# A change to a kernel

A Trainium2 kernel in raw Bass. Each change is traced through the code before it is run; then its result is given, and at the end why.

## The inputs

From the reference program:

~~~python
kernel_name = 'mk_conv_seq_d2_conv_nchw1024_62cbb2'
~~~

The reference program's inputs, by name, type and shape:

~~~text
x: float32 [64, 1024, 14, 14]
L0_conv_w1: float32 [256, 1024, 1, 1]
L0_conv_b1: float32 [256]
L0_conv_g1: float32 [256]
L0_conv_be1: float32 [256]
L0_conv_w2: float32 [256, 256, 3, 3]
L0_conv_b2: float32 [256]
L0_conv_g2: float32 [256]
L0_conv_be2: float32 [256]
L0_conv_w3: float32 [1024, 256, 1, 1]
L0_conv_b3: float32 [1024]
L0_conv_g3: float32 [1024]
L0_conv_be3: float32 [1024]
L0_conv_residual_scale: float32 [1]
L1_conv_w1: float32 [64, 128, 144]
L1_conv_b1: float32 [8192]
L1_conv_w2: float32 [64, 16, 128]
L1_conv_b2: float32 [1024]
~~~

## The kernel

This version passes the check below. Parts that the changes do not touch are left out, as marked.

~~~python
from contextlib import ExitStack
import numpy as np
import concourse.bass as bass
from concourse import mybir
F32 = mybir.dt.float32
F32R = mybir.dt.float32r
ACT = mybir.ActivationFunctionType
ALU = mybir.AluOpType
P = 128
N_IMG, C_IN, H, W = 64, 1024, 14, 14
C_MID = 256
PAIRS = N_IMG // 2
COLS = 2 * H * W
T = N_IMG * H * W
PAD = 2 * (H + 2) * (W + 2)
KT = C_IN // P
MT = C_MID // P
BODIES = PAIRS // 2
TAPS = [(r, c) for r in (-1, 0, 1) for c in (-1, 0, 1)]
BN_EPS = 1e-5
GROUPS, GC, HID = 64, 16, 128
SHIFTS = [(0, 0)] + [t for t in TAPS if t != (0, 0)]
PASSES = 4
WPP = GROUPS // PASSES
WT = 3
OCT = 8
LAG = 6
BANKS = 4
HB = 8
QUARTER = P // 4
W_STAGES = (0, 2, 6, 10, 14)
W_STEPS = W_STAGES[-1]
def group_of(k):
    return pow(9, -1, GROUPS) * k % GROUPS
def shift_of(k, tile):
    s = (9 * group_of(k) * GC) // C_IN
    return s + 1 if tile and k // OCT + 1 == KT else s
PARAMS = {}
_at = 0
for _name, _n in (("b1", MT), ("g1", MT), ("be1", MT), ("b2", MT), ("g2", MT), ("be2", MT),
                  ("b3", KT), ("g3", KT), ("be3", KT), ("rs", 1), ("hid_b", GROUPS), ("out_b", KT)):
    PARAMS[_name] = (_at, _at + _n)
    _at += _n
N_PARAMS = _at
def build(nc, x, w1, w2, w3, wmain, wside, wout_a, wout_b, params, out):
    y3 = nc.dram_tensor("y3_spill", [C_IN, T], F32).ap()
    x_t = x.rearrange("(t p) n -> p t n", p=P)
    y3_t = y3.rearrange("(t p) n -> p t n", p=P)
    out_t = out.rearrange("(t p) n -> p t n", p=P)
    with ExitStack() as ctx:
        par = ctx.enter_context(nc.sbuf_tensor("par", [P, N_PARAMS], F32))
        coef = ctx.enter_context(nc.sbuf_tensor("coef", [P, KT, 2], F32))
        mv = ctx.enter_context(nc.sbuf_tensor("mv", [P, KT, 2], F32))
        tmp = ctx.enter_context(nc.sbuf_tensor("tmp", [P, 4, KT], F32))
        sp = ctx.enter_context(nc.sbuf_tensor("sp", [P, 8], F32))
        par_in = ctx.enter_context(nc.semaphore("par_in"))
        def pv(name):
            a, b = PARAMS[name]
            return par[:, a:b]
        with ExitStack() as mid:
            y = mid.enter_context(nc.sbuf_tensor("y", [P, MT, T], F32))
            stats = mid.enter_context(nc.sbuf_tensor("stats", [P, MT, PAIRS, 6], F32))
            conv1(nc, x_t, w1, y, stats, par, params, par_in, pv, sp)
            conv2(nc, w2, y, stats, mv, tmp, coef, pv)
            conv3(nc, w3, y, stats, mv, tmp, coef, pv, y3_t)
        layer1(nc, x, x_t, y3, y3_t, out_t, wmain, wside, wout_a, wout_b, mv, tmp, coef, pv, sp)
def split(nc, dve, hi, lo, v, done, count):
    nc.vector.tensor_copy(hi, v).then_inc(done, 1)
    dve.wait_ge(done, count + 1)
    nc.vector.tensor_tensor(lo, v, hi.bitcast(F32), ALU.subtract).then_inc(done, 1)
    return count + 2
def bn_coefficients(nc, dve, step, count, scale, shift, mv, tmp, b, g, be, n, sqrt_in, sqrt_out, by=None):
    def then(ins):
        nonlocal count
        count += 1
        ins.then_inc(step, 1)
        dve.wait_ge(step, count)
    mean, var = mv[:, 0:n, 0], mv[:, 0:n, 1]
    v, r, e, m = (tmp[:, i, 0:n] for i in range(4))
    then(nc.vector.tensor_tensor(m, mean, b, ALU.add))
    nc.vector.tensor_scalar(v, var, BN_EPS, None, ALU.add).then_inc(sqrt_in, 1)
    dve.wait_ge(sqrt_out, 1)
    then(nc.vector.reciprocal(r, r))
    then(nc.vector.tensor_tensor(e, v, r, ALU.mult))
    then(nc.vector.tensor_tensor(e, e, r, ALU.mult))
    then(nc.vector.tensor_scalar(e, e, -0.5, 1.5, ALU.mult, ALU.add))
    then(nc.vector.tensor_tensor(r, r, e, ALU.mult))
    then(nc.vector.tensor_tensor(scale, r, g, ALU.mult))
    then(nc.vector.tensor_tensor(m, b, m, ALU.subtract))
    then(nc.vector.tensor_tensor(m, m, scale, ALU.mult))
    then(nc.vector.tensor_tensor(shift, m, be, ALU.add))
    if by is not None:
        then(nc.vector.tensor_scalar(scale, scale, by, None, ALU.mult))
        then(nc.vector.tensor_scalar(shift, shift, by, None, ALU.mult))
    return count
# ... lines 96 to 99 left out
def conv1(nc, x_t, w1, y, stats, par, params, par_in, pv, sp):
    with ExitStack() as c:
        sb = lambda name, shape, dt: c.enter_context(nc.sbuf_tensor(name, shape, dt))
        sem = lambda name: c.enter_context(nc.semaphore(name))
# ... lines 104 to 109 left out
        ps = c.enter_context(nc.psum_tensor("a_ps", [P, 4, 512], F32))
# ... lines 111 to 118 left out
        def _(sync):
            sync.dma_start(w_f[:, :, :], w1.rearrange("(t p) m -> p t m", p=P)).then_inc(w_in, 16)
            def load(n, s):
                sync.dma_start(x_f[:, s, :, :], x_t[:, :, bass.ds(n * COLS, COLS)]).then_inc(x_in[s], 16)
            for s in range(2):
                load(s, s)
            sync.dma_start(par[:, :], params).then_inc(par_in, 16)
            def body(i, last):
                for s in range(2):
                    if not last:
                        sync.wait_ge(lo_done, i * 2 + s + 1)
                        load(i * 2 + s + 2, s)
            over_bodies(sync, body)
            sync.wait_ge(par_in, 16)
        @block.scalar
        def _(act):
            def hi(s, uses):
                act.wait_ge(x_in[s], uses * 16)
                nc.scalar.activation(x_hi[:, s, :, :], x_f[:, s, :, :], ACT.Copy).then_inc(hi_done, 1)
            for s in range(2):
                hi(s, 1)
            softplus_act(nc, act, sp, sp_step, sp_exp, sp_ln)
            def body(i, last):
                for s in range(2):
                    for m in range(MT):
                        act.wait_ge(conv_done, i * 4 + 2 * s + m + 1)
                        nc.scalar.activation(y[:, m, bass.ds((i * 2 + s) * COLS, COLS)], ps[:, 2 * s + m, 0:COLS],
                                             ACT.Copy).then_inc(y_done, 1)
                    if not last:
                        hi(s, i + 2)
            over_bodies(act, body)
        @block.vector
        def _(dve):
            dve.wait_ge(w_in, 16)
            split(nc, dve, w_hi[:, :, :], w_lo[:, :, :], w_f[:, :, :], w_split, 0)
            def lo(s, n):
                dve.wait_ge(hi_done, n + 1)
                nc.vector.tensor_tensor(x_lo[:, s, :, :], x_f[:, s, :, :], x_hi[:, s, :, :].bitcast(F32),
                                        ALU.subtract).then_inc(lo_done, 1)
            for s in range(2):
                lo(s, s)
            dve.wait_ge(par_in, 16)
            softplus_dve(nc, dve, sp, pv("rs"), sp_step, sp_exp, sp_ln)
            def body(i, last):
                for s in range(2):
                    for m in range(MT):
                        dve.wait_ge(y_done, i * 4 + 2 * s + m + 1)
                        nc.vector.bn_stats(stats[:, m, bass.ds(i * 2 + s, 1), :].rearrange("p a b -> p (a b)"),
                                           y[:, m, bass.ds((i * 2 + s) * COLS, COLS)])
                    if not last:
                        lo(s, i * 2 + s + 2)
            over_bodies(dve, body)
        @block.tensor
        def _(pe):
            pe.wait_ge(w_split, 2)
            def body(i, last):
                for s in range(2):
                    pe.wait_ge(lo_done, i * 2 + s + 1)
                    for m in range(MT):
                        steps = [(w, v, k) for k in range(KT) for w, v in ((w_hi, x_hi), (w_lo, x_hi), (w_hi, x_lo))]
                        for at, (w, v, k) in enumerate(steps):
                            last_mm = nc.tensor.matmul(ps[:, 2 * s + m, 0:COLS], w[:, k, m * P:(m + 1) * P],
                                                       v[:, s, k, :], start=at == 0, stop=at == len(steps) - 1)
                        last_mm.then_inc(conv_done, 1)
            over_bodies(pe, body)
def conv2(nc, w2, y, stats, mv, tmp, coef, pv):
# ... lines 185 to 187 left out
    with ExitStack() as c:
        sb = lambda name, shape, dt: c.enter_context(nc.sbuf_tensor(name, shape, dt))
        sem = lambda name: c.enter_context(nc.semaphore(name))
# ... lines 191 to 201 left out
        bank = [[c.enter_context(nc.psum_tensor(f"b_m{f}{m}", [P, 512], F32)) for m in range(MT)] for f in range(4)]
        w_in = [sem(f"b_w_in{k}") for k in range(MT)]
        w_step, pads_done = sem("b_w_step"), sem("b_pads_done")
# ... lines 205 to 215 left out
        def _(sync):
            w2_t = w2.rearrange("(t p) (a b) m -> p t a b m", p=P, a=3)
            for k in range(MT):
                sync.dma_start(w_f[k], w2_t[:, k, :, :, :]).then_inc(w_in[k], 16)
            for k in range(MT):
                sync.wait_ge(w_in[k], 16)
        @block.gpsimd
        def _(pool):
            nc.gpsimd.memset(z[:, :], 0.0).then_inc(pads_done, 1)
            z_rows = z[:, :].rearrange("p (i h w) -> p i h w", h=H + 2, w=W + 2)
            row = lambda a: z_rows[:, :, a:a + H - 1:2, :]
            v_rows = v_f[:, :, :].rearrange("p k (i h w) -> p (k i) h w", i=4, w=W + 2)
            def transform(u):
                pool.wait_ge(z_done, u + 1)
                for f, (a, b, op) in enumerate(((0, 2, ALU.subtract), (1, 2, ALU.add), (2, 1, ALU.subtract),
                                                (1, 3, ALU.subtract))):
                    if f or not (isinstance(u, int) and u == 0):
                        pool.wait_ge(lo_done, u * 4 + f)
                    nc.gpsimd.tensor_tensor(v_rows, row(a), row(b), op).then_inc(v_done, 1)
            transform(0)
            with pool.Fori(1, units) as u:
                transform(u)
        @block.scalar
        def _(act):
            act.wait_ge(sqrt_in, 1)
            nc.scalar.activation(tmp[:, 1, 0:MT], tmp[:, 0, 0:MT], ACT.Sqrt).then_inc(sqrt_out, 1)
            act.wait_ge(bn_done, 1)
            act.wait_ge(pads_done, 1)
            def relu(u):
                for k in range(MT):
                    src = y[:, k, bass.ds(u * 2 * COLS, 2 * COLS)].rearrange("p (i h w) -> p i h w", h=H, w=W)
                    dst = z[:, :].rearrange("p (k i h w) -> p k i h w", k=MT, h=H + 2, w=W + 2)
                    ins = nc.scalar.activation(dst[:, k, :, 1:1 + H, 1:1 + W], src, ACT.Relu, bias=coef[:, k, 1:2],
                                               scale=coef[:, k, 0:1])
                ins.then_inc(z_done, 1)
            def hi(u, f):
                act.wait_ge(v_done, u * 4 + f + 1)
                nc.scalar.activation(v_hi[:, f, :, :], v_f[:, :, :], ACT.Copy).then_inc(hi_done, 1)
            relu(0)
            for f in range(4):
                hi(0, f)
            def unit(u, last):
                if not last:
                    act.wait_ge(v_done, u * 4 + 4)
                    relu(u + 1)
                for f in range(4):
                    act.wait_ge(mm_done, u * 4 + f + 1)
                    if f == 2:
                        for m in range(MT):
                            nc.scalar.activation(m2_f[:, m, :], bank[2][m][:, 0:COLS], ACT.Copy).then_inc(m2_done, 1)
                    if not last:
                        hi(u + 1, f)
            over_units(act, unit)
# ... lines 269 to 283 left out
            def then(ins):
                nonlocal count
                count += 1
                ins.then_inc(w_step, 1)
                dve.wait_ge(w_step, count)
# ... lines 289 to 338 left out
        @block.tensor
        def _(pe):
            ready = (2 * MT, 4 * MT + 8 * MT - 2 * MT, 12 * MT, 12 * MT)
            def unit(u, last):
                for f in range(4):
                    if isinstance(u, int) and u == 0:
                        pe.wait_ge(w_step, ready[f])
                    elif f == 0:
                        pe.wait_ge(even_done, u * 2)
                    pe.wait_ge(lo_done, u * 4 + f + 1)
                    for m in range(MT):
                        steps = [(w, v, k, b) for k in range(MT) for b in range(3)
                                 for w, v in ((w_hi, v_hi), (w_lo, v_hi), (w_hi, v_lo))]
                        for at, (w, v, k, b) in enumerate(steps):
                            rhs = v[:, f, k, :].rearrange("p (r w) -> p r w", w=W + 2)[:, :, b:b + W]
                            ins = nc.tensor.matmul(bank[f][m][:, 0:COLS], w[:, k, f, b, m * P:(m + 1) * P], rhs,
                                                   start=at == 0, stop=at == len(steps) - 1)
                    ins.then_inc(mm_done, 1)
            over_units(pe, unit)
def inner(v, r=0, c=0):
    return v.rearrange("p (i h w) -> p i h w", i=2, h=H + 2)[:, :, 1 + r:1 + r + H, 1 + c:1 + c + W]
def rows(v):
    return v.rearrange("p (i h w) -> p i h w", i=2, h=H)
def softplus_dve(nc, dve, sp, rs, step, exp_done, ln_done):
    col = lambda i: sp[:, i:i + 1]
    n = [0]
    def then(ins):
        n[0] += 1
        ins.then_inc(step, 1)
        dve.wait_ge(step, n[0])
    then(nc.vector.tensor_scalar(col(1), rs, -1.0, None, ALU.mult))
# ... lines 370 to 381 left out
    then(nc.vector.tensor_tensor(col(0), col(0), col(4), ALU.add))
def softplus_act(nc, act, sp, step, exp_done, ln_done):
    act.wait_ge(step, 2)
    nc.scalar.activation(sp[:, 2:3], sp[:, 1:2], ACT.Exp).then_inc(exp_done, 1)
    act.wait_ge(step, 3)
    nc.scalar.activation(sp[:, 4:5], sp[:, 3:4], ACT.Ln).then_inc(ln_done, 1)
def conv3(nc, w3, y, stats, mv, tmp, coef, pv, y3_t):
    with ExitStack() as c:
        sb = lambda name, shape, dt: c.enter_context(nc.sbuf_tensor(name, shape, dt))
        sem = lambda name: c.enter_context(nc.semaphore(name))
# ... lines 392 to 399 left out
        ps = c.enter_context(nc.psum_tensor("c_ps", [P, 8, 512], F32))
# ... lines 401 to 408 left out
        def _(sync):
            sync.dma_start(w_f[:, :, :], w3.rearrange("(t p) m -> p t m", p=P)).then_inc(w_in, 16)
            def body(i, last):
                for s in range(2):
                    sync.wait_ge(y_done, (i * 2 + s + 1) * KT)
                    sync.dma_start(y3_t[:, :, bass.ds((i * 2 + s) * COLS, COLS)], y3s[:, s, :, :])\
                        .then_inc(stored[s], 16)
            over_bodies(sync, body)
            for s in range(2):
                sync.wait_ge(stored[s], BODIES * 16)
        @block.scalar
        def _(act):
            act.wait_ge(sqrt_in, 1)
            nc.scalar.activation(tmp[:, 1, 0:MT], tmp[:, 0, 0:MT], ACT.Sqrt).then_inc(sqrt_out, 1)
            act.wait_ge(bn_done, 1)
            def z(n, s):
                for m in range(MT):
                    src = y[:, m, bass.ds(n * COLS, COLS)]
                    sc, sh = coef[:, m, 0:1], coef[:, m, 1:2]
                    nc.scalar.activation(z_f[:, s, m, :], src, ACT.Relu, bias=sh, scale=sc)
                    nc.scalar.activation(z_hi[:, s, m, :], src, ACT.Relu, bias=sh, scale=sc).then_inc(z_done, 1)
            for s in range(2):
                z(s, s)
            def body(i, first, last):
                for s in range(2):
                    if not first:
                        act.wait_ge(stored[s], i * 16)
                    for m in range(KT):
                        act.wait_ge(conv_done, (i * 2 + s) * KT + m + 1)
                        nc.scalar.activation(y3s[:, s, m, :], ps[:, 4 * s + m % 4, 0:COLS],
                                             ACT.Copy).then_inc(y_done, 1)
                    if not last:
                        z(i * 2 + s + 2, s)
            body(0, True, False)
            with act.Fori(1, BODIES - 1) as i:
                body(i, False, False)
            body(BODIES - 1, False, True)
        @block.vector
        def _(dve):
            step = 0
            for m in range(MT):
                nc.vector.bn_aggr(mv[:, m, :], stats[:, m, :, :].rearrange("p a b -> p (a b)")).then_inc(bn_step, 1)
                step += 1
            dve.wait_ge(bn_step, step)
            step = bn_coefficients(nc, dve, bn_step, step, coef[:, 0:MT, 0], coef[:, 0:MT, 1], mv, tmp,
                                   pv("b2"), pv("g2"), pv("be2"), MT, sqrt_in, sqrt_out)
            nc.vector.memset(tmp[:, 2, 0:1], 0.0).then_inc(bn_done, 1)
            dve.wait_ge(w_in, 16)
            split(nc, dve, w_hi[:, :, :], w_lo[:, :, :], w_f[:, :, :], w_split, 0)
            def lo(n, s):
                dve.wait_ge(z_done, n * 2 + MT)
                nc.vector.tensor_tensor(z_lo[:, s, :, :], z_f[:, s, :, :], z_hi[:, s, :, :].bitcast(F32),
                                        ALU.subtract).then_inc(lo_done, 1)
            for s in range(2):
                lo(s, s)
            def body(i, last):
                for s in range(2):
                    for m in range(KT):
                        dve.wait_ge(y_done, (i * 2 + s) * KT + m + 1)
                        nc.vector.bn_stats(stats3[:, m, bass.ds(i * 2 + s, 1), :].rearrange("p a b -> p (a b)"),
                                           y3s[:, s, m, :])
                    if not last:
                        lo(i * 2 + s + 2, s)
            over_bodies(dve, body)
            nc.vector.memset(tmp[:, 3, 0:1], 0.0).then_inc(bn_step, 1)
            dve.wait_ge(bn_step, step + 1)
            for m in range(KT):
                nc.vector.bn_aggr(mv[:, m, :], stats3[:, m, :, :].rearrange("p a b -> p (a b)")).then_inc(agg, 1)
        @block.tensor
        def _(pe):
            pe.wait_ge(w_split, 2)
            def body(i, last):
                for s in range(2):
                    pe.wait_ge(lo_done, i * 2 + s + 1)
                    for m in range(KT):
                        if m >= 4:
                            pe.wait_ge(y_done, (i * 2 + s) * KT + m - 3)
                        steps = [(w, v, k) for k in range(MT) for w, v in ((w_hi, z_hi), (w_lo, z_hi), (w_hi, z_lo))]
                        for at, (w, v, k) in enumerate(steps):
                            last_mm = nc.tensor.matmul(ps[:, 4 * s + m % 4, 0:COLS], w[:, k, m * P:(m + 1) * P],
                                                       v[:, s, k, :], start=at == 0, stop=at == len(steps) - 1)
                        last_mm.then_inc(conv_done, 1)
            over_bodies(pe, body)
def diagonal(a, c, n, start):
    length, stride = a.shape[1], P - GC
    if c == KT - 1:
        parts = ((0, KT // 2, GC * c), (KT // 2, KT // 2, GC * c + KT // 2 * stride))
    else:
        parts = ((0, KT - 1 - c, P * (c + 1) + stride), (KT - 1 - c, c + 1, GC * c))
    for q, count, row in parts:
        first = a[row:row + 1, bass.ds(start, n)]
        yield q * GC, count * GC, bass.AP(a.tensor, first.offset, [[stride * length, count], [length, GC], [1, n]])
def later(at, d):
    p, i, s = at
    i, s = (i + 1, s) if d == 2 else (i + s, 1 - s)
    if isinstance(i, int) and i == BODIES:
        p, i = p + 1, 0
    return (p, i, s) if p < PASSES else None
def before(at):
    p, i, s = at
    if s:
        return p, i, 0
    if isinstance(i, int) and i == 0:
        return (p - 1, BODIES - 1, 1) if p else None
    return p, i - 1, 1
def over_steps(engine, step):
    for p in range(PASSES):
        for s in range(2):
            step((p, 0, s))
        with engine.Fori(1, BODIES - 1) as i:
            for s in range(2):
                step((p, i, s))
        for s in range(2):
            step((p, BODIES - 1, s))
def layer1(nc, x, x_t, y3, y3_t, out_t, wmain, wside, wout_a, wout_b, mv, tmp, coef, pv, sp):
    coef_dram = nc.dram_tensor("coef_spill", [C_IN, 2], F32).ap()
    with ExitStack() as c:
        sb = lambda name, shape, dt: c.enter_context(nc.sbuf_tensor(name, shape, dt))
        sem = lambda name: c.enter_context(nc.semaphore(name))
        bank = lambda name: c.enter_context(nc.psum_tensor(name, [P, 512], F32))
        coef_sk = sb("d_coef_sk", [P, KT, 2], F32)
        w_raw = sb("d_w_raw", [P, WPP * P], F32)
        w_main_hi, w_main_lo, w_side, w_side_lo, w_out = (
            [sb(f"d_w_{name}{s}", [P, n, P], F32R) for s in range(2)]
            for name, n in (("main_hi", WPP), ("main_lo", WPP), ("side", WPP), ("side_lo", WPP // 2), ("out", WPP)))
        x_win = sb("d_x_win", [P, 2, WT, COLS], F32)
        y_win = sb("d_y_win", [P, 2, WT, COLS], F32)
        x_res = sb("d_x_res", [P, 2, 2, COLS], F32)
        y_res = sb("d_y_res", [P, 2, 2, COLS], F32)
        v_hi = sb("d_v_hi", [P, 2, WT, PAD], F32R)
        v_lo = sb("d_v_lo", [P, 2, WT, PAD], F32R)
        low = sb("d_low", [P, 2, 2, PAD], F32R)
        upp = sb("d_upp", [P, 2, 2, PAD], F32R)
        low3 = sb("d_low3", [P, 2, 2, PAD], F32R)
        upp3 = sb("d_upp3", [P, 2, 2, PAD], F32R)
        h_f = sb("d_h", [P, BANKS, COLS], F32)
        h_hi = sb("d_h_hi", [P, HB, COLS], F32R)
        h_lo = sb("d_h_lo", [P, HB, COLS], F32R)
        part = sb("d_part", [P, 2, COLS], F32)
        res = sb("d_res", [P, 4, COLS], F32)
        hid = [bank(f"d_hid{b}") for b in range(BANKS)]
        acc = [[bank(f"d_acc{oo}{h}") for h in range(2)] for oo in range(2)]
        raw_in, w_step, pads_done = sem("d_raw_in"), sem("d_w_step"), sem("d_pads_done")
        sk_in, bn_step, sqrt_in, sqrt_out, bn_done = (
            sem(f"d_{n}") for n in ("sk_in", "bn_step", "sqrt_in", "sqrt_out", "bn_done"))
        win_in, res_in, low_in, upp_in, low3_in, upp3_in = (
            [sem(f"d_{n}_in{s}") for s in range(2)] for n in ("win", "res", "low", "upp", "low3", "upp3"))
        win_sum, win_relu, win_lo = sem("d_win_sum"), sem("d_win_relu"), sem("d_win_lo")
        res_sum, res_relu = sem("d_res_sum"), sem("d_res_relu")
        first_done, h_done, hi_done, lo_done = (
            sem(f"d_{n}") for n in ("first_done", "h_done", "hi_done", "lo_done"))
        oct_done, part_done, comb_done, fin_done = (
# ... lines 561 to 567 left out
        def _(sync):
            def load_window(at):
                p, _, s = at
                third = (2 * p + 2) % KT
                cols = bass.ds(pair(at) * COLS, COLS)
                for dst, src in ((x_win, x_t), (y_win, y3_t)):
                    sync.dma_start(dst[:, s, 0:2, :], src[:, 2 * p:2 * p + 2, cols]).then_inc(win_in[s], 16)
                    sync.dma_start(dst[:, s, 2, :], src[:, third, cols]).then_inc(win_in[s], 16)
            def load_residual(at):
                p, _, s = at
                for oo in range(2):
                    for dst, src in ((x_res, x), (y_res, y3)):
                        for first, count, pattern in diagonal(src, 2 * p + oo, COLS, pair(at) * COLS):
                            sync.dma_start(dst[first:first + count, s, oo, :], pattern).then_inc(res_in[s], 16)
            def load_stacks(at):
                s = at[2]
                sync.wait_ge(win_lo, (number(at) + 1) * WT)
                for dst, done, row, t, parts in ((low3, low3_in, 0, 1, (v_hi, v_hi, v_lo)),
                                                 (low, low_in, 0, 1, (v_hi, v_lo)),
                                                 (upp, upp_in, P // 2, 0, (v_hi, v_lo)),
                                                 (upp3, upp3_in, P - QUARTER, 0, (v_hi, v_hi, v_lo))):
                    size = QUARTER if len(parts) == 3 else P // 2
                    for n, src in enumerate(parts):
                        sync.dma_start(dst[n * size:(n + 1) * size, s, :, :].bitcast(F32),
                                       src[row:row + size, s, t:t + 2, :].bitcast(F32)).then_inc(done[s], 16)
            def load_raw(p, stage):
                if p or stage:
                    sync.wait_ge(w_step, W_STEPS * p + W_STAGES[stage])
                if stage < 2:
                    src = (wmain, wside)[stage]
                    sync.dma_start(w_raw[:, :], src[:, p * WPP * P:(p + 1) * WPP * P]).then_inc(raw_in, 16)
                else:
                    first = (p * WPP + (stage - 2) * OCT) * P
                    for n, src in enumerate((wout_a, wout_b)):
                        sync.dma_start(w_raw[:, n * OCT * P:(n + 1) * OCT * P], src[:, first:first + OCT * P])\
                            .then_inc(raw_in, 16)
            def store(at, oo):
                o = 2 * at[2] + oo
                sync.wait_ge(fin_done, number(at) * 2 + oo + 1)
                sync.dma_start(out_t[:, 2 * at[0] + oo, bass.ds(pair(at) * COLS, COLS)], res[:, o, :])\
                    .then_inc(stored[o], 16)
            load_window((0, 0, 0))
            load_raw(0, 0)
            load_raw(0, 1)
            load_stacks((0, 0, 0))
            load_raw(0, 2)
            load_window((0, 0, 1))
            load_raw(0, 3)
            load_residual((0, 0, 0))
            sync.wait_ge(bn_done, 1)
            sync.dma_start(coef_dram.rearrange("(t p) a -> p t a", p=P), coef[:, :, :]).then_inc(stored[3], 16)
            sync.wait_ge(stored[3], 16)
            for tile in range(KT):
                for first, count, pattern in diagonal(coef_dram, tile, 2, 0):
                    sync.dma_start(coef_sk[first:first + count, tile, :], pattern).then_inc(sk_in, 16)
            def step(at):
                p, i, s = at
                prepare = isinstance(i, int) and p + 1 < PASSES
                if prepare and i == 0:
                    load_raw(p + 1, s)
                if (then := later(at, 2)) is not None:
                    sync.wait_ge(win_lo, (number(at) + 1) * WT)
                    load_window(then)
                then = later(at, 1)
                if then is not None:
                    load_stacks(then)
                if (prev := before(at)) is not None:
                    store(prev, 1)
                if then is not None:
                    load_residual(then)
                store(at, 0)
                if prepare and (i, s) in ((0, 1), (BODIES - 1, 0)):
                    load_raw(p + 1, 3 - s)
            over_steps(sync, step)
            store((PASSES - 1, BODIES - 1, 1), 1)
            for o in range(4):
                sync.wait_ge(stored[o], 16 * (PASSES * BODIES + (o == 3)))
        @block.gpsimd
        def _(pool):
            nc.gpsimd.memset(v_hi[:, :, :, :].bitcast(F32), 0.0).then_inc(pads_done, 1)
            nc.gpsimd.memset(v_lo[:, :, :, :].bitcast(F32), 0.0).then_inc(pads_done, 1)
            def window_lo(at, t):
                s = at[2]
                pool.wait_ge(win_relu, number(at) * WT + t + 1)
                nc.gpsimd.tensor_tensor(inner(v_lo[:, s, t, :]), rows(x_win[:, s, t, :]),
                                        inner(v_hi[:, s, t, :]).bitcast(F32), ALU.subtract).then_inc(win_lo, 1)
            def finish(at, oo):
                o = 2 * at[2] + oo
                pool.wait_ge(comb_done, number(at) * 2 + oo + 1)
                pool.wait_ge(res_relu, number(at) * 2 + oo + 1)
                nc.gpsimd.tensor_tensor(res[:, o, :], res[:, o, :], x_res[:, at[2], oo, :],
                                        ALU.add).then_inc(fin_done, 1)
            for t in range(WT):
                window_lo((0, 0, 0), t)
            def step(at):
                if (then := later(at, 1)) is not None:
                    for t in range(WT):
                        window_lo(then, t)
                if (prev := before(at)) is not None:
                    finish(prev, 1)
                finish(at, 0)
            over_steps(pool, step)
            finish((PASSES - 1, BODIES - 1, 1), 1)
        @block.scalar
        def _(act):
            act.wait_ge(sqrt_in, 1)
            nc.scalar.activation(tmp[:, 1, :], tmp[:, 0, :], ACT.Sqrt).then_inc(sqrt_out, 1)
            act.wait_ge(bn_done, 1)
            act.wait_ge(pads_done, 2)
            def window_tile(at, t):
                p, _, s = at
                shift = coef[:, (2 * p + t) % KT, 1:2]
                act.wait_ge(win_sum, number(at) * WT + t + 1)
                nc.scalar.activation(inner(v_hi[:, s, t, :]), rows(y_win[:, s, t, :]), ACT.Relu, bias=shift)
                nc.scalar.activation(x_win[:, s, t, :], y_win[:, s, t, :], ACT.Relu, bias=shift).then_inc(win_relu, 1)
# ... lines 683 to 687 left out
            def move_low_parts(at, oo):
                act.wait_ge(oct_done, number(at) * 2 + oo + 1)
                nc.scalar.activation(part[P // 2:P, oo, :], acc[oo][0][0:P // 2, 0:COLS], ACT.Copy)
                nc.scalar.activation(part[0:P // 2, oo, :], acc[oo][1][P // 2:P, 0:COLS], ACT.Copy)\
                    .then_inc(part_done, 1)
            for t in range(WT):
                window_tile((0, 0, 0), t)
            def step(at):
                p = at[0]
                hb = pv("hid_b")
                for g in range(WPP):
                    k, b = p * WPP + g, g % BANKS
                    act.wait_ge(first_done, number(at) * WPP + g + 1)
                    if g >= BANKS or before(at) is not None:
                        act.wait_ge(lo_done, number(at) * (WPP // 2) + g // 2 - BANKS // 2 + 1)
                    nc.scalar.activation(h_f[:, b, :], hid[b][:, 0:COLS], ACT.Relu,
                                         bias=hb[:, k:k + 1]).then_inc(h_done, 1)
                    if g in (0, 1, 2) and (then := later(at, 1)) is not None:
                        window_tile(then, g)
                    if g in (9, 11):
                        residual_tile(at, g // 2 - 4)
                    if g == 5 and (prev := before(at)) is not None:
                        move_low_parts(prev, 1)
                    if g == 13:
                        move_low_parts(at, 0)
            over_steps(act, step)
            move_low_parts((PASSES - 1, BODIES - 1, 1), 1)
        @block.vector
        def _(dve):
            for tile in (low3, upp3):
                nc.vector.memset(tile[3 * QUARTER:P, :, :, :].bitcast(F32), 0.0)
            bn_coefficients(nc, dve, bn_step, 0, coef[:, :, 0], coef[:, :, 1], mv, tmp, pv("b3"), pv("g3"),
                            pv("be3"), KT, sqrt_in, sqrt_out, by=sp[:, 0:1])
            nc.vector.memset(sp[:, 7:8], 0.0).then_inc(bn_done, 1)
            dve.wait_ge(pads_done, 2)
            def window_sum(at, t):
                p, _, s = at
                dve.wait_ge(win_in[s], fills(at) * 64)
                nc.vector.scalar_tensor_tensor(y_win[:, s, t, :], y_win[:, s, t, :], coef[:, (2 * p + t) % KT, 0:1],
                                               x_win[:, s, t, :], op0=ALU.mult, op1=ALU.add).then_inc(win_sum, 1)
            def residual_sum(at, oo):
                p, _, s = at
                dve.wait_ge(res_in[s], fills(at) * 128)
                nc.vector.scalar_tensor_tensor(y_res[:, s, oo, :], y_res[:, s, oo, :],
                                               coef_sk[:, 2 * p + oo, 0:1], x_res[:, s, oo, :],
                                               op0=ALU.mult, op1=ALU.add).then_inc(res_sum, 1)
            def combine(at, oo):
                p, _, s = at
                o = 2 * s + oo
                dve.wait_ge(part_done, number(at) * 2 + oo + 1)
                if o == 3:
                    dve.wait_ge(stored[o], fills(at) * 16)
                elif not (isinstance(at[1], int) and p == at[1] == 0):
                    dve.wait_ge(stored[o], fills(at) * 16 - 16)
                for half, h in ((slice(P // 2, P), 0), (slice(0, P // 2), 1)):
                    ins = nc.vector.scalar_tensor_tensor(
                        res[half, o, :], acc[oo][h][half, 0:COLS], pv("out_b")[half, 2 * p + oo:2 * p + oo + 1],
                        part[half, oo, :], op0=ALU.add, op1=ALU.add)
                ins.then_inc(comb_done, 1)
            def weights(p, stage):
                b, count = p % 2, W_STEPS * p + W_STAGES[stage]
                raw = w_raw[:, :].rearrange("p (g m) -> p g m", m=P)
                octets = lambda a: a.rearrange("p (o j) m -> p o j m", o=2)
                dve.wait_ge(raw_in, 96 * p + (16, 32, 64, 96)[stage])
                def then(ins):
                    nonlocal count
                    count += 1
                    ins.then_inc(w_step, 1)
                    dve.wait_ge(w_step, count)
                if stage == 0:
                    then(nc.vector.tensor_copy(w_main_hi[b][:, :, :], raw))
                    then(nc.vector.tensor_tensor(w_main_lo[b][:, :, :], raw, w_main_hi[b][:, :, :].bitcast(F32),
                                                 ALU.subtract))
                elif stage == 1:
                    then(nc.vector.tensor_copy(w_side[b][:, :, :], raw))
                    hi, half = octets(w_side[b][:, :, :]), slice(2, 6)
                    then(nc.vector.tensor_tensor(octets(w_side_lo[b][:, :, :]), octets(raw)[:, :, half, :],
                                                 hi[:, :, half, :].bitcast(F32), ALU.subtract))
                    second = slice(QUARTER, 2 * QUARTER)
                    for js in (slice(0, 2), slice(6, 8)):
                        then(nc.vector.tensor_tensor(hi[second, :, js, :], octets(raw)[second, :, js, :],
                                                     hi[second, :, js, :].bitcast(F32), ALU.subtract))
                else:
                    w = w_out[b][:, (stage - 2) * OCT:(stage - 1) * OCT, :]
                    raw_a, raw_b = raw[:, 0:OCT, :], raw[:, OCT:2 * OCT, :]
                    then(nc.vector.tensor_copy(w, raw_b))
                    then(nc.vector.tensor_tensor(raw_b, raw_b, w.bitcast(F32), ALU.subtract))
                    then(nc.vector.tensor_copy(w, raw_a))
                    then(nc.vector.tensor_tensor(w, w.bitcast(F32), raw_b, ALU.add))
            for t in range(WT):
                window_sum((0, 0, 0), t)
            for stage in range(4):
                weights(0, stage)
            for t in range(WT):
                window_sum((0, 0, 1), t)
            dve.wait_ge(sk_in, 2 * KT * 16)
            def step(at):
                p, i, s = at
                for g in range(0, WPP, 2):
                    b, f = g % HB, g % BANKS
                    count = number(at) * (WPP // 2) + g // 2 + 1
                    dve.wait_ge(h_done, number(at) * WPP + g + 2)
                    nc.vector.tensor_copy(h_hi[:, b:b + 2, :], h_f[:, f:f + 2, :]).then_inc(hi_done, 1)
                    if g == 6 and (prev := before(at)) is not None:
                        combine(prev, 1)
                    if g == 8:
                        residual_sum(at, 0)
                        residual_sum(at, 1)
                    if g in (10, 12, 14) and (then := later(at, 2)) is not None:
                        window_sum(then, g // 2 - 5)
                    if g == 14:
                        combine(at, 0)
                    if isinstance(i, int) and p + 1 < PASSES and g == 12:
                        weights(p + 1, s if i == 0 else 2 + s)
                    dve.wait_ge(hi_done, count)
                    nc.vector.tensor_tensor(h_lo[:, b:b + 2, :], h_f[:, f:f + 2, :],
                                            h_hi[:, b:b + 2, :].bitcast(F32), ALU.subtract).then_inc(lo_done, 1)
            over_steps(dve, step)
            combine((PASSES - 1, BODIES - 1, 1), 1)
        @block.tensor
        def _(pe):
            def first_product(at, g):
                p, i, s = at
                b, k = p % 2, p * WPP + g
                oo, j = divmod(g, OCT)
                quarter = j in (0, 1, 6, 7)
                if g == 0:
                    if isinstance(i, int) and (i, s) == (0, 0):
                        pe.wait_ge(w_step, W_STEPS * p + W_STAGES[2])
                    pe.wait_ge(win_lo, (number(at) + 1) * WT)
                if g in (0, 2, 4, 6):
                    pe.wait_ge((low3_in, low_in, upp_in, upp3_in)[g // 2][s], fills(at) * (48 if quarter else 32))
                if g >= BANKS or before(at) is not None:
                    pe.wait_ge(h_done, number(at) * WPP + g - BANKS + 1)
                if j < OCT // 2:
                    main, side, main_tile, side_tile = oo, low3 if quarter else low, 0, 1
                else:
                    main, side, main_tile, side_tile = oo + 1, upp3 if quarter else upp, 1, 0
                at_main, at_side = (SHIFTS[shift_of(k, t)] for t in (main_tile, side_tile))
                products = [(w_main_hi, g, v_hi[:, s, main, :], at_main), (w_main_lo, g, v_hi[:, s, main, :], at_main),
                            (w_main_hi, g, v_lo[:, s, main, :], at_main), (w_side, g, side[:, s, oo, :], at_side)]
                if not quarter:
                    products.append((w_side_lo, 4 * oo + j - 2, side[:, s, oo, :], at_side))
                for n, (w, at_w, v, shift) in enumerate(products):
                    ins = nc.tensor.matmul(hid[g % BANKS][:, 0:COLS], w[b][:, at_w, :], inner(v, *shift),
                                           start=n == 0, stop=n == len(products) - 1)
                ins.then_inc(first_done, 1)
            def second_product(at, g):
                p = at[0]
                oo, j = divmod(g, OCT)
                if j == 0 and isinstance(at[1], int) and at[1] == at[2] == 0:
                    pe.wait_ge(w_step, W_STEPS * p + W_STAGES[3 + oo])
                pe.wait_ge(lo_done, number(at) * (WPP // 2) + g // 2 + 1)
                h, q = divmod(j, OCT // 2)
                for n, v in enumerate((h_hi, h_lo)):
                    ins = nc.tensor.matmul(acc[oo][h][:, 0:COLS], w_out[p % 2][:, g, :], v[:, g % HB, :],
                                           start=q == n == 0, stop=q == OCT // 2 - 1 and n == 1)
                if j == OCT - 1:
                    ins.then_inc(oct_done, 1)
            for g in range(LAG):
                first_product((0, 0, 0), g)
            def step(at):
                for g in range(0, WPP, 2):
                    for g1 in (g + LAG, g + LAG + 1):
                        if g1 < WPP:
                            first_product(at, g1)
                        elif (then := later(at, 1)) is not None:
                            first_product(then, g1 - WPP)
                    second_product(at, g)
                    second_product(at, g + 1)
# ... lines 858 to 880 left out
def kernel(x, L0_conv_w1, L0_conv_b1, L0_conv_g1, L0_conv_be1, L0_conv_w2, L0_conv_b2, L0_conv_g2, L0_conv_be2,
# ... lines 882 to 885 left out
    wmain, wside, wout_a, wout_b, out_b = window_weights(np.asarray(L1_conv_w1), np.asarray(L1_conv_w2),
                                                         np.asarray(L1_conv_b2))
# ... lines 888 to 902 left out
    args = [nc.dram_tensor(name, a.shape, mybir.dt.from_np(a.dtype), kind="ExternalInput").ap()
            for name, a in arrays.items()]
    out = nc.dram_tensor("out_dram", [C_IN, T], F32, kind="ExternalOutput").ap()
# ... lines 906 to 914 left out
~~~

## The check

Each version is built for the chip and then run in the instruction-level simulator with its race detector on. The run must end, and the outputs must be finite and agree with the reference within bounds. A version can fail by a data race, a semaphore race, a deadlock, NaN or inf, wrong values, a read of memory that it has not written, or a refusal by the build. The simulator fills memory that was never written with NaN and refuses most reads of bytes that still belong to an earlier tile.

## Change 1, to the kernel above

~~~diff
--- before.py
+++ after.py
@@ -28,8 +28,9 @@
 BANKS = 4
 HB = 8
 QUARTER = P // 4
-W_STAGES = (0, 2, 6, 10, 14)
-W_STEPS = W_STAGES[-1]
+W_AT = (0, 4, 8, 12)
+STAGES = 4
+STEPS = 4
 def group_of(k):
     return pow(9, -1, GROUPS) * k % GROUPS
 def shift_of(k, tile):
@@ -63,7 +64,7 @@
             conv1(nc, x_t, w1, y, stats, par, params, par_in, pv, sp)
             conv2(nc, w2, y, stats, mv, tmp, coef, pv)
             conv3(nc, w3, y, stats, mv, tmp, coef, pv, y3_t)
-        layer1(nc, x, x_t, y3, y3_t, out_t, wmain, wside, wout_a, wout_b, mv, tmp, coef, pv, sp)
+        layer1(nc, x, x_t, y3, y3_t, out_t, (wmain, wside, wout_a, wout_b), mv, tmp, coef, pv, sp)
 def split(nc, dve, hi, lo, v, done, count):
     nc.vector.tensor_copy(hi, v).then_inc(done, 1)
     dve.wait_ge(done, count + 1)
@@ -520,21 +521,24 @@
                 step((p, i, s))
         for s in range(2):
             step((p, BODIES - 1, s))
-def layer1(nc, x, x_t, y3, y3_t, out_t, wmain, wside, wout_a, wout_b, mv, tmp, coef, pv, sp):
+def layer1(nc, x, x_t, y3, y3_t, out_t, sources, mv, tmp, coef, pv, sp):
     coef_dram = nc.dram_tensor("coef_spill", [C_IN, 2], F32).ap()
     with ExitStack() as c:
         sb = lambda name, shape, dt: c.enter_context(nc.sbuf_tensor(name, shape, dt))
         sem = lambda name: c.enter_context(nc.semaphore(name))
         bank = lambda name: c.enter_context(nc.psum_tensor(name, [P, 512], F32))
         coef_sk = sb("d_coef_sk", [P, KT, 2], F32)
-        w_raw = sb("d_w_raw", [P, WPP * P], F32)
+        w_raw = sb("d_w_raw", [P, WPP, P], F32)
         w_main_hi, w_main_lo, w_side, w_side_lo, w_out = (
             [sb(f"d_w_{name}{s}", [P, n, P], F32R) for s in range(2)]
             for name, n in (("main_hi", WPP), ("main_lo", WPP), ("side", WPP), ("side_lo", WPP // 2), ("out", WPP)))
         x_win = sb("d_x_win", [P, 2, WT, COLS], F32)
         y_win = sb("d_y_win", [P, 2, WT, COLS], F32)
-        x_res = sb("d_x_res", [P, 2, 2, COLS], F32)
-        y_res = sb("d_y_res", [P, 2, 2, COLS], F32)
+        xy_res = sb("d_xy_res", [P, 2 * 4 * COLS], F32)
+        x_res, y_res = (xy_res[:, n * 4 * COLS:(n + 1) * 4 * COLS].rearrange("p (s o n) -> p s o n", s=2, o=2)
+                        for n in range(2))
+        raw_bufs = (w_raw[:, :, :], xy_res[:, 0:WPP * P].rearrange("p (g m) -> p g m", m=P))
+        raw_at = lambda p, stage: stage % 2 if p == 0 else 0
         v_hi = sb("d_v_hi", [P, 2, WT, PAD], F32R)
         v_lo = sb("d_v_lo", [P, 2, WT, PAD], F32R)
         low = sb("d_low", [P, 2, 2, PAD], F32R)
@@ -548,7 +552,8 @@
         res = sb("d_res", [P, 4, COLS], F32)
         hid = [bank(f"d_hid{b}") for b in range(BANKS)]
         acc = [[bank(f"d_acc{oo}{h}") for h in range(2)] for oo in range(2)]
-        raw_in, w_step, pads_done = sem("d_raw_in"), sem("d_w_step"), sem("d_pads_done")
+        raw_in = [sem(f"d_raw_in{n}") for n in range(2)]
+        w_step, pads_done, zeros_done = (sem(f"d_{n}") for n in ("w_step", "pads_done", "zeros_done"))
         sk_in, bn_step, sqrt_in, sqrt_out, bn_done = (
             sem(f"d_{n}") for n in ("sk_in", "bn_step", "sqrt_in", "sqrt_out", "bn_done"))
         win_in, res_in, low_in, upp_in, low3_in, upp3_in = (
@@ -591,16 +596,19 @@
                         sync.dma_start(dst[n * size:(n + 1) * size, s, :, :].bitcast(F32),
                                        src[row:row + size, s, t:t + 2, :].bitcast(F32)).then_inc(done[s], 16)
             def load_raw(p, stage):
-                if p or stage:
-                    sync.wait_ge(w_step, W_STEPS * p + W_STAGES[stage])
+                dst = raw_bufs[raw_at(p, stage)]
+                used = (p * STAGES + stage) * STEPS if p else (stage - 1) * STEPS
+                if used > 0:
+                    sync.wait_ge(w_step, used)
                 if stage < 2:
-                    src = (wmain, wside)[stage]
-                    sync.dma_start(w_raw[:, :], src[:, p * WPP * P:(p + 1) * WPP * P]).then_inc(raw_in, 16)
+                    parts = ((dst, sources[stage], p * WPP),)
                 else:
-                    first = (p * WPP + (stage - 2) * OCT) * P
-                    for n, src in enumerate((wout_a, wout_b)):
-                        sync.dma_start(w_raw[:, n * OCT * P:(n + 1) * OCT * P], src[:, first:first + OCT * P])\
-                            .then_inc(raw_in, 16)
+                    parts = ((dst[:, n * OCT:(n + 1) * OCT, :], sources[2 + n], p * WPP + (stage - 2) * OCT)
+                             for n in range(2))
+                for to, src, first in parts:
+                    n = to.shape[1]
+                    sync.dma_start(to, src[:, first * P:(first + n) * P].rearrange("p (g m) -> p g m", m=P))\
+                        .then_inc(raw_in[raw_at(p, stage)], 16)
             def store(at, oo):
                 o = 2 * at[2] + oo
                 sync.wait_ge(fin_done, number(at) * 2 + oo + 1)
@@ -613,13 +621,14 @@
             load_raw(0, 2)
             load_window((0, 0, 1))
             load_raw(0, 3)
-            load_residual((0, 0, 0))
             sync.wait_ge(bn_done, 1)
             sync.dma_start(coef_dram.rearrange("(t p) a -> p t a", p=P), coef[:, :, :]).then_inc(stored[3], 16)
             sync.wait_ge(stored[3], 16)
             for tile in range(KT):
                 for first, count, pattern in diagonal(coef_dram, tile, 2, 0):
                     sync.dma_start(coef_sk[first:first + count, tile, :], pattern).then_inc(sk_in, 16)
+            sync.wait_ge(w_step, STAGES * STEPS)
+            load_residual((0, 0, 0))
             def step(at):
                 p, i, s = at
                 prepare = isinstance(i, int) and p + 1 < PASSES
@@ -659,6 +668,10 @@
                                         ALU.add).then_inc(fin_done, 1)
             for t in range(WT):
                 window_lo((0, 0, 0), t)
+            pool.wait_ge(win_lo, WT)
+            for tile in (low3, upp3):
+                nc.gpsimd.memset(tile[3 * QUARTER:P, :, :, :].bitcast(F32), 0.0).then_inc(zeros_done, 1)
+            pool.wait_ge(zeros_done, 2)
             def step(at):
                 if (then := later(at, 1)) is not None:
                     for t in range(WT):
@@ -714,8 +727,6 @@
             move_low_parts((PASSES - 1, BODIES - 1, 1), 1)
         @block.vector
         def _(dve):
-            for tile in (low3, upp3):
-                nc.vector.memset(tile[3 * QUARTER:P, :, :, :].bitcast(F32), 0.0)
             bn_coefficients(nc, dve, bn_step, 0, coef[:, :, 0], coef[:, :, 1], mv, tmp, pv("b3"), pv("g3"),
                             pv("be3"), KT, sqrt_in, sqrt_out, by=sp[:, 0:1])
             nc.vector.memset(sp[:, 7:8], 0.0).then_inc(bn_done, 1)
@@ -744,40 +755,47 @@
                         res[half, o, :], acc[oo][h][half, 0:COLS], pv("out_b")[half, 2 * p + oo:2 * p + oo + 1],
                         part[half, oo, :], op0=ALU.add, op1=ALU.add)
                 ins.then_inc(comb_done, 1)
-            def weights(p, stage):
-                b, count = p % 2, W_STEPS * p + W_STAGES[stage]
-                raw = w_raw[:, :].rearrange("p (g m) -> p g m", m=P)
+            def weights(p, stage, n):
+                b, count = p % 2, (p * STAGES + stage) * STEPS + n
+                raw = raw_bufs[raw_at(p, stage)]
                 octets = lambda a: a.rearrange("p (o j) m -> p o j m", o=2)
-                dve.wait_ge(raw_in, 96 * p + (16, 32, 64, 96)[stage])
-                def then(ins):
-                    nonlocal count
-                    count += 1
-                    ins.then_inc(w_step, 1)
+                if count:
                     dve.wait_ge(w_step, count)
+                if n == 0:
+                    loads = 3 + 6 * (p - 1) + (1, 2, 4, 6)[stage] if p else (1, 1, 3, 3)[stage]
+                    dve.wait_ge(raw_in[raw_at(p, stage)], 16 * loads)
                 if stage == 0:
-                    then(nc.vector.tensor_copy(w_main_hi[b][:, :, :], raw))
-                    then(nc.vector.tensor_tensor(w_main_lo[b][:, :, :], raw, w_main_hi[b][:, :, :].bitcast(F32),
-                                                 ALU.subtract))
+                    half = slice(n // 2 * OCT, (n // 2 + 1) * OCT)
+                    raw, hi, lo = raw[:, half, :], w_main_hi[b][:, half, :], w_main_lo[b][:, half, :]
+                    if n % 2 == 0:
+                        ins = nc.vector.tensor_copy(hi, raw)
+                    else:
+                        ins = nc.vector.tensor_tensor(lo, raw, hi.bitcast(F32), ALU.subtract)
+                elif stage == 1 and n == 0:
+                    ins = nc.vector.tensor_copy(w_side[b][:, :, :], raw)
                 elif stage == 1:
-                    then(nc.vector.tensor_copy(w_side[b][:, :, :], raw))
-                    hi, half = octets(w_side[b][:, :, :]), slice(2, 6)
-                    then(nc.vector.tensor_tensor(octets(w_side_lo[b][:, :, :]), octets(raw)[:, :, half, :],
-                                                 hi[:, :, half, :].bitcast(F32), ALU.subtract))
-                    second = slice(QUARTER, 2 * QUARTER)
-                    for js in (slice(0, 2), slice(6, 8)):
-                        then(nc.vector.tensor_tensor(hi[second, :, js, :], octets(raw)[second, :, js, :],
-                                                     hi[second, :, js, :].bitcast(F32), ALU.subtract))
+                    hi, js = octets(w_side[b][:, :, :]), (slice(2, 6), slice(0, 2), slice(6, 8))[n - 1]
+                    rows = slice(0, P) if n == 1 else slice(QUARTER, 2 * QUARTER)
+                    lo = octets(w_side_lo[b][:, :, :]) if n == 1 else hi[rows, :, js, :]
+                    ins = nc.vector.tensor_tensor(lo, octets(raw)[rows, :, js, :], hi[rows, :, js, :].bitcast(F32),
+                                                  ALU.subtract)
                 else:
                     w = w_out[b][:, (stage - 2) * OCT:(stage - 1) * OCT, :]
                     raw_a, raw_b = raw[:, 0:OCT, :], raw[:, OCT:2 * OCT, :]
-                    then(nc.vector.tensor_copy(w, raw_b))
-                    then(nc.vector.tensor_tensor(raw_b, raw_b, w.bitcast(F32), ALU.subtract))
-                    then(nc.vector.tensor_copy(w, raw_a))
-                    then(nc.vector.tensor_tensor(w, w.bitcast(F32), raw_b, ALU.add))
+                    if n == 0:
+                        ins = nc.vector.tensor_copy(w, raw_b)
+                    elif n == 1:
+                        ins = nc.vector.tensor_tensor(raw_b, raw_b, w.bitcast(F32), ALU.subtract)
+                    elif n == 2:
+                        ins = nc.vector.tensor_copy(w, raw_a)
+                    else:
+                        ins = nc.vector.tensor_tensor(w, w.bitcast(F32), raw_b, ALU.add)
+                ins.then_inc(w_step, 1)
             for t in range(WT):
                 window_sum((0, 0, 0), t)
-            for stage in range(4):
-                weights(0, stage)
+            for stage in range(STAGES):
+                for n in range(STEPS):
+                    weights(0, stage, n)
             for t in range(WT):
                 window_sum((0, 0, 1), t)
             dve.wait_ge(sk_in, 2 * KT * 16)
@@ -797,8 +815,8 @@
                         window_sum(then, g // 2 - 5)
                     if g == 14:
                         combine(at, 0)
-                    if isinstance(i, int) and p + 1 < PASSES and g == 12:
-                        weights(p + 1, s if i == 0 else 2 + s)
+                    if isinstance(i, int) and p + 1 < PASSES and g in W_AT:
+                        weights(p + 1, s if i == 0 else 2 + s, W_AT.index(g))
                     dve.wait_ge(hi_done, count)
                     nc.vector.tensor_tensor(h_lo[:, b:b + 2, :], h_f[:, f:f + 2, :],
                                             h_hi[:, b:b + 2, :].bitcast(F32), ALU.subtract).then_inc(lo_done, 1)
@@ -813,8 +831,10 @@
                 quarter = j in (0, 1, 6, 7)
                 if g == 0:
                     if isinstance(i, int) and (i, s) == (0, 0):
-                        pe.wait_ge(w_step, W_STEPS * p + W_STAGES[2])
+                        pe.wait_ge(w_step, (p * STAGES + 2) * STEPS)
                     pe.wait_ge(win_lo, (number(at) + 1) * WT)
+                if g in (0, 6) and before(at) is None:
+                    pe.wait_ge(zeros_done, 1 if g == 0 else 2)
                 if g in (0, 2, 4, 6):
                     pe.wait_ge((low3_in, low_in, upp_in, upp3_in)[g // 2][s], fills(at) * (48 if quarter else 32))
                 if g >= BANKS or before(at) is not None:
@@ -836,7 +856,7 @@
                 p = at[0]
                 oo, j = divmod(g, OCT)
                 if j == 0 and isinstance(at[1], int) and at[1] == at[2] == 0:
-                    pe.wait_ge(w_step, W_STEPS * p + W_STAGES[3 + oo])
+                    pe.wait_ge(w_step, (p * STAGES + 3 + oo) * STEPS)
                 pe.wait_ge(lo_done, number(at) * (WPP // 2) + g // 2 + 1)
                 h, q = divmod(j, OCT // 2)
                 for n, v in enumerate((h_hi, h_lo)):
~~~

### Trace

1. The diff, hunk by hunk.
   - Constants: `W_STAGES`/`W_STEPS` become `W_AT = (0, 4, 8, 12)`, `STAGES = 4`, `STEPS = 4`.
   - `layer1` takes one tuple `sources` in place of four weight arguments.
   - `w_raw` becomes `[P, WPP, P]`; `x_res` and `y_res` become views of `xy_res`; `raw_bufs` and `raw_at` add a second raw buffer over the start of `xy_res`.
   - `raw_in` becomes two semaphores; `zeros_done` is new.
   - `load_raw` has new waits, destinations and sources.
   - `load_residual((0, 0, 0))` moves behind `sync.wait_ge(w_step, STAGES * STEPS)`.
   - The zeroing of `low3`/`upp3` rows 96..127 moves from the Vector engine to GpSimd.
   - `weights(p, stage, n)` issues one instruction per call, at g = 0, 4, 8, 12.
   - The PE waits on `w_step` are re-expressed, and it waits on `zeros_done`.

2. Names and shapes. `sources[0..3]` is wmain, wside, wout_a, wout_b, so `sources[stage]` and `sources[2 + n]` pick what the old code picked. For stage 0 of p = 1, `first` = 16 and n = 16, so the columns are 2048:4096, as before. For stage 3 of p = 0, `first` = 8, so columns 1024:2048 fill each half of `dst`. The `n` inside the generator has its own scope. In `weights`, `rows` shadows the global function only there, where that function is not used. No printed line still names `W_STEPS` or `W_STAGES`.

3. Space. `xy_res` has 2*4*392 = 3136 floats, exactly the old two tensors. The raw view takes 2048 of them, in bounds, covering `x_res` (1568) and 480 floats of `y_res`. There is no growth.

4. Does the alias race? Writers of `raw_bufs[1]` are `load_raw(0, 1)` and `load_raw(0, 3)`; stage 3 n=1 also writes `raw_b` there. `raw_at` is 0 for every p > 0, so the last touch is stage 3 n=3 of p = 0, whose increment makes `w_step` 16. The first residual DMA is issued after `sync.wait_ge(w_step, STAGES * STEPS)` = 16, and all later residual DMAs follow on the same issuing queue, past that wait. The Vector engine's residual reads wait on `res_in`. The alias is safe.

5. Do raw loads overwrite live data? For p = 0: `used` is -4, 0, 4, 8. Stages 0 and 1 go to empty buffers; stage 2 reuses buffer 0 after stage 0's four steps; stage 3 reuses buffer 1 after `w_step` reaches 8, stage 1's end. For p = 1: 16, 20, 24, 28, each after the preceding stage. All `w_step` increments are on the Vector engine and each is preceded by `dve.wait_ge(w_step, count)`, so every level has one meaning.

6. Counts on `raw_in`. Buffer 0 at p = 0: one DMA for stage 0 (16), two more for stage 2 (48). Buffer 1: 16, then 48. The table `(1, 1, 3, 3)` agrees. At p = 1: 3+1, 3+2, 3+4, 3+6, thus 64, 80, 112, 144; at p = 2 the base is 9. A DMA page of the Trainium skill warns that two DMAs in flight on one semaphore can satisfy a partial count. Here stage 2's load is issued only after stage 0 was consumed, and a stage's two DMAs are awaited together at their full sum. No partial count is met.

7. The startup order, asked as a deadlock question. Sync: window, raw 0, raw 1, then `load_stacks` waiting `win_lo` 3. The Vector engine issues `window_sum((0,0,0))` before any weights, so ACT and GpSimd deliver `win_lo`. Raw 2 waits 4, raw 3 waits 8, both produced from loads already issued. `load_window((0,0,1))` is issued before the wait for 8. The coefficient loads need `bn_done`, given earlier. The wait for 16 needs stage 3, loaded already. Every link is upstream, so it moves.

8. Steady-state deadlock, the new early wait at g = 0. At (0,0,0) g = 0 the Vector engine waits `raw_in[0]` 64; sync issues that load at the start of its step (0,0,0). At (0,0,1) g = 0 it waits 80; that load heads sync's step (0,0,1), so sync must first finish (0,0,0), including `store(at, 0)`. That needs `comb_done` from `combine(at, 0)` at g == 14 of the Vector step already finished, plus ACT's g = 13 move, PE's g = 7 and GpSimd's `finish`, none waiting on the stalled instruction. GpSimd's `window_lo(then, t)` before it needs ACT's g = 0..2 of that finished step. `load_raw(p+1, 2)` ends sync's (0,0,1), waiting for 24, reached at g = 12 there. At (15,0) g = 0 it is long loaded. `load_raw(p+1, 3)` ends sync's (15,0), after `w_step` 28 from that step's g = 12; the Vector engine stalls at (15,1) g = 0 until it lands. At a pass change (1,0,0), sync needs `store((0,15,1), 0)`, whose combine preceded. No cycle appears.

9. Does writing earlier, at g = 0 rather than 12, clobber weights PE still reads? `weights(p+1, 0, 0)` at (p,0,0) writes set (p+1) % 2, read last by pass p-1. Just before, the Vector engine waited `h_done` for g = 0 and 1 of (p,0,0), and ACT waited `first_done` for them. The TensorE page states matmuls complete in program order, so all first products of pass p-1 are done. For `w_out`, the writes come at (p,15,*), a whole pass after the last reader. For p = 0, set 1 is fresh. Ordered.

10. Values. Stage 0: n = 0,1 do groups 0..7 high then low, n = 2,3 do 8..15. Stage 1: copy, low part of js 2:6 into four columns per octet, then js 0:2 and 6:8 on partitions 32..63, matching the old sequence. Both SBUF inputs start on the same partition. Stages 2 and 3 repeat the old four operations. The read-after-write between calls is closed by the `w_step` wait at the next call.

11. PE waits. First products need stages 0 and 1: (4p+2)*4 = 8 or 24. Second products need 12 and 16 (plus 16p). These match. For pass p+1, first products begin inside (p,15,1) needing 24, reached at (0,1). Stage 3's level, 32, comes at (p,15,1) g = 12, which PE meets only at g = 8 of the next pass. It is available.

12. Zeros. GpSimd writes rows 96..127 of SBUF; the stack DMAs write rows 0..95, so they are disjoint. PE reads `low3` first at g = 0 after `zeros_done` 1, and `upp3` first at g = 6 after 2; later reads follow on PE. The increments come from one engine, one per memset, in order; the GpSimd page makes completion cover all eight cores' landed writes. `pool.wait_ge(win_lo, WT)` is met by GpSimd's own three instructions. The removed Vector memsets had no increment, so no wait lost its source.

13. `residual_tile` and the helpers `number`, `pair` and `fills` are left out; `x_res` and `y_res` keep their four indices, so nothing printed suggests trouble there.

14. Weighing. No fault was followed to a failure. The riskiest new access is stage 1 and 3 raw data lying in `xy_res`; `sync.wait_ge(w_step, STAGES * STEPS)` ahead of the moved `load_residual((0, 0, 0))` closes it. Residual doubt lies in unseen lines and the handling of the views. The forecast is a pass.

Verdict before the run: it passes the check (chance of passing: 88 in 100).

### Result

The version passed the check.

## Why change 1 passed

A near version failed with a data race:

~~~text
RaceCondition: Serialization hazard (Pool instruction with Q7 core 6 writing SBUF partitions 96-111 then Pool instruction with Q7 core 0 writing SBUF partitions 96-111): the earlier instruction is Pool instruction #75 and engine Pool is only synchronized with Pool instructions through #72 when the current instruction issues; two Q7 cores both reading, or both writing, the same 16 SBUF partitions at the same time can corrupt data and hang the Pool engine (seen on trn2 hardware). Make the Pool engine wait for the earlier instruction's completion before it issues the current one.
Earlier instruction:
[cut]
~~~

From that version to this one:

~~~diff
--- before.py
+++ after.py
@@ -669,6 +669,8 @@
             for t in range(WT):
                 window_lo((0, 0, 0), t)
+            pool.wait_ge(win_lo, WT)
             for tile in (low3, upp3):
                 nc.gpsimd.memset(tile[3 * QUARTER:P, :, :, :].bitcast(F32), 0.0).then_inc(zeros_done, 1)
+            pool.wait_ge(zeros_done, 2)
             def step(at):
                 if (then := later(at, 1)) is not None:
~~~

The delicate place is GpSimd's startup, where the zeroing of `low3` and `upp3` now follows three `window_lo` subtractions on the same engine. The tensors differ, but their partitions overlap. `window_lo` covers all 128 partitions from start 0, so core 6 writes 96-111. The memsets start at partition 3 * 32 = 96, so core 0 writes 96-111.

The rule comes from the message: two Q7 cores writing the same 16 partitions at once can corrupt data and hang the engine. The Trainium skill's GPSIMD page adds that consecutive Pool instructions are no barrier between cores.

`pool.wait_ge(win_lo, WT)` needs 3, and only the three earlier subtractions can supply it, so all are complete before the first memset. The near version lacks it. Its message has Pool synchronized only through #72 while #75 writes; #75 is likely the third `window_lo`, and the later instruction likely the first memset, since the text is cut.

`pool.wait_ge(zeros_done, 2)` guards the reverse order, memset then the next `window_lo`; no run tests it alone. The two memsets share a start partition, so the same cores serve the same partitions.

The aliased raw buffer is held by `sync.wait_ge(w_step, STAGES * STEPS)`. The simulator pass settles nothing about the chip.

The trace in hindsight. The forecast was right, but its reasons missed the tightest risk. Step 12 judged the zeroing by bytes and by PE's reads; it noted that `pool.wait_ge(win_lo, WT)` "is met by GpSimd's own three instructions" without asking what it protects, and did not examine cores sharing partitions. Steps 4 and 8 carried the rest, closing the alias and the earlier weight waits.

Step 5 is false in "each is preceded by `dve.wait_ge(w_step, count)`": for p = 0, stage 0, n = 0 the count is 0 and `if count:` skips the wait. It is harmless, being the first increment.

Step 13 rested on the left-out `residual_tile` and helpers. The pass settles, for the simulator, the doubts about unseen lines and the views in step 14.

To carry over. When a compute instruction moves to GpSimd with a start partition other than that of its neighbours, map each operand's partitions to cores from its own start. Check that a completion wait separates it from the Pool instructions on both sides, even when the tensors differ.
